# A change to a kernel

A Trainium2 kernel in raw Bass. Each change is traced through the code before it is run; then its result is given, and at the end why.

## The inputs

The reference program's inputs, by name, type and shape:

~~~text
x: float32 [32, 64, 128]
ctx_1024: float32 [32, 1601, 128]
mask_BxS2_bk0: bool [32, 1601]
L0_xattn_ln_x_g: float32 [128]
L0_xattn_ln_x_b: float32 [128]
L0_xattn_ln_l_g: float32 [128]
L0_xattn_ln_l_b: float32 [128]
L0_xattn_Wq: float32 [128, 1024]
L0_xattn_Wkv: float32 [128, 2048]
L0_xattn_Wout: float32 [1024, 128]
L0_xattn_ln_o_g: float32 [128]
L0_xattn_ln_o_b: float32 [128]
L0_attn_Wq: float32 [128, 128]
L0_attn_bq: float32 [128]
L0_attn_Wk: float32 [128, 128]
L0_attn_bk: float32 [128]
L0_attn_Wv: float32 [128, 128]
L0_attn_bv: float32 [128]
L0_attn_Wo: float32 [128, 128]
L0_attn_bo: float32 [128]
L0_attn_slopes: float32 [16]
L0_ffn_clip_x: float32 [1]
L0_ffn_clip_down: float32 [1]
L0_ffn_w_gate: float32 [352, 128]
L0_ffn_w_up: float32 [352, 128]
L0_ffn_w_down: float32 [128, 352]
~~~

## The kernel

This version passes the check below. Parts that the changes do not touch are left out, as marked.

~~~python
from contextlib import ExitStack
import numpy as np
import concourse.bass as bass
from concourse import mybir
F32 = mybir.dt.float32
F16 = mybir.dt.float16
BF16 = mybir.dt.bfloat16
U8 = mybir.dt.uint8
I32 = mybir.dt.int32
ALU = mybir.AluOpType
ACT = mybir.ActivationFunctionType
AX = mybir.AxisListType
B, M, N, D, H, E = 32, 64, 1601, 128, 16, 64
HQ = H * M
PAIRS = B // 2
P = 128
HALF = HQ // 2
LAG = 2
RING = 4
SRING = 2
EPS = 1e-5
AH, AE = 16, 8
FF = 352
FC = [(0, 128), (128, 128), (256, 96)]
TOK = B * M
MAGIC = 12582912.0
QMAX = 127.0
NEG16, NEG32 = -60000.0, -1e30
LATE = dict(scales=4, round=[5, 6], awT=8, fwT=[9, 10], fwdT=11, wdrow=12)
class Plan:
    def __init__(self, first, at):
# ... lines 32 to 37 left out
        self.CTX_DMAS = 3 if self.PAIRED else 2
        self.LAT = 1 if self.PAIRED else 2
        self.steps = []
        for tile in range(self.TILES):
            self.steps += [(tile, None)] if self.PAIRED and tile < 2 else [(tile, 0), (tile, 1)]
        self.STEPS = len(self.steps)
# ... lines 44 to 49 left out
        self.at = at
        self.POOL_LO = [t for t in range(self.STEPS) if t not in at["DVE_LO"]]
    def rows(self, t):
        tile, half = self.steps[t]
        return P if half is None or tile > 1 else (M, self.TAIL)[tile]
    def chunk(self, tile):
        return self.CH - 1 if tile == 1 else tile - 2
    def row_jobs(self, t):
        return [m for m, step in enumerate(self.at["T"]) if step == t]
    def query_jobs(self, t):
        return [j for j, step in enumerate(self.at["Q"]) if step == t]
    def max_jobs(self, t):
        j0 = self.JOB_MAX + sum(u for w, u in self.at["MAX"].items() if w < t)
        return range(j0, j0 + self.at["MAX"].get(t, 0))
WHOLE = Plan(0, dict(
    STATS={14: (0, 5), 15: (5, 9), 16: (9, 13)}, AGGR=17, RSTD=18, XHAT=20, MASK=21,
    T=[0, 1, 2, 3], Q=[4, 5, 6, 7], XT=8, XLO={9: (0, 3), 10: (3, 6), 11: (6, 9), 12: (9, 11), 13: (11, 13)},
    MAX={**{t: 3 for t in range(11, 21)}, 21: 2}, MT=23,
    DVE_LO=[4, 5, 6, 7], RDEN=8, UN=12,
    PROJ=[14, 15, 16, 17], M0=19, P0=19, X1=21, M1=22, P1=23, XH=24, XHT=25, XHT_OUT=26, QKV=27, QKV_OUT=28,
    VBLK=29, KEXP=[30, 31], SC=[34, 36], ALIBI=[35, 37], EXP=40, PT=[41, 43], PT_OUT=[42, 44],
    PV=45, CX=47, CXT=48, CXT_OUT=49, WO=50, X2=51, P2=51, XF=53))
WINDOW = Plan(N - 448, dict(
    STATS={4: (0, 4)}, AGGR=4, RSTD=5, XHAT=6, MASK=6,
    T=[0], Q=[0, 1, 1, 2], XT=2, XLO={3: (0, 4)}, MAX={2: 1, 3: 2, 4: 2, 5: 3}, MT=5,
    DVE_LO=[1, 7], RDEN=3, UN=6,
    PROJ=[8, 9], M0=10, P0=10, X1=11, M1=11, P1=12, XH=13, XHT=14, XHT_OUT=14, QKV=15, QKV_OUT=15,
    VBLK=16, KEXP=[16, 17], SC=[18, 20], ALIBI=[19, 21], EXP=22, PT=[23, 24], PT_OUT=[23, 24],
    PV=25, CX=26, CXT=27, CXT_OUT=27, WO=28, X2=29, P2=30, XF=31))
def program(nc, x, ctx, mask, lnx_g, lnx_b, lnl_g, lnl_b, wq, wkv, wout, lno_g, lno_b,
            a_wq, a_bq, a_wk, a_bk, a_wv, a_bv, a_wo, a_bo, slopes, clip_x, clip_d, w_gate, w_up, w_down, out):
    es = ExitStack()
    with es:
        sb = lambda name, shape, dt: es.enter_context(nc.sbuf_tensor(name, shape, dt))
        def happened(value):
            return not isinstance(value, int) or value > 0
        s_a_hi = es.enter_context(nc.semaphore("a_hi"))
        s_amax_ready = es.enter_context(nc.semaphore("amax_ready"))
        s_consts = es.enter_context(nc.semaphore("consts"))
        s_ctx_moments = es.enter_context(nc.semaphore("ctx_moments"))
        s_ctx_rstd = es.enter_context(nc.semaphore("ctx_rstd"))
        s_ctx_ve = es.enter_context(nc.semaphore("ctx_ve"))
        s_cxT_ready = es.enter_context(nc.semaphore("cxT_ready"))
        s_cx_ready = es.enter_context(nc.semaphore("cx_ready"))
        s_den_loaded = es.enter_context(nc.semaphore("den_loaded"))
        s_den_stored = es.enter_context(nc.semaphore("den_stored"))
        s_diag_ready = es.enter_context(nc.semaphore("diag_ready"))
        s_down_made = es.enter_context(nc.semaphore("down_made"))
        s_dsum_ready = es.enter_context(nc.semaphore("dsum_ready"))
        s_den_col = es.enter_context(nc.semaphore("den_col"))
        s_lnT_loaded = es.enter_context(nc.semaphore("lnT_loaded"))
        s_early_max = es.enter_context(nc.semaphore("early_max"))
        s_early_top = es.enter_context(nc.semaphore("early_top"))
        s_early_ready = es.enter_context(nc.semaphore("early_ready"))
        s_dve_link = es.enter_context(nc.semaphore("dve_link"))
        s_ff_jobs = es.enter_context(nc.semaphore("ff_jobs"))
        s_fwq_ready = es.enter_context(nc.semaphore("fwq_ready"))
        s_gate_made = es.enter_context(nc.semaphore("gate_made"))
        s_h_ready = es.enter_context(nc.semaphore("h_ready"))
        s_h_rounded = es.enter_context(nc.semaphore("h_rounded"))
        s_hmax_row = es.enter_context(nc.semaphore("hmax_row"))
        s_hmax_one = es.enter_context(nc.semaphore("hmax_one"))
        s_hgmax_ready = es.enter_context(nc.semaphore("hgmax_ready"))
        s_hmax_ready = es.enter_context(nc.semaphore("hmax_ready"))
        s_hq_ready = es.enter_context(nc.semaphore("hq_ready"))
        s_hscale_ready = es.enter_context(nc.semaphore("hscale_ready"))
        s_ident = es.enter_context(nc.semaphore("ident"))
        s_ident_cast = es.enter_context(nc.semaphore("ident_cast"))
        s_in_aw = es.enter_context(nc.semaphore("in_aw"))
        s_in_fw = es.enter_context(nc.semaphore("in_fw"))
        s_in_lat = es.enter_context(nc.semaphore("in_lat"))
        s_in_small = es.enter_context(nc.semaphore("in_small"))
        s_in_wq = es.enter_context(nc.semaphore("in_wq"))
        s_in_wkv = es.enter_context(nc.semaphore("in_wkv"))
        s_in_wout = es.enter_context(nc.semaphore("in_wout"))
        s_in_rows = es.enter_context(nc.semaphore("in_rows"))
        s_maps_ready = es.enter_context(nc.semaphore("maps_ready"))
        s_late_made = es.enter_context(nc.semaphore("late_made"))
        s_late_act = es.enter_context(nc.semaphore("late_act"))
        s_late_dve = es.enter_context(nc.semaphore("late_dve"))
        s_jobs_made = es.enter_context(nc.semaphore("jobs_made"))
        s_jobs_taken = es.enter_context(nc.semaphore("jobs_taken"))
        s_kexp_ready = es.enter_context(nc.semaphore("kexp_ready"))
        s_lat_loaded = es.enter_context(nc.semaphore("lat_loaded"))
        s_lat_moments = es.enter_context(nc.semaphore("lat_moments"))
        s_lat_rstd = es.enter_context(nc.semaphore("lat_rstd"))
        s_lat_stored = es.enter_context(nc.semaphore("lat_stored"))
        s_lat_ve = es.enter_context(nc.semaphore("lat_ve"))
        s_lhat_ready = es.enter_context(nc.semaphore("lhat_ready"))
        s_lnT_ready = es.enter_context(nc.semaphore("lnT_ready"))
        s_lt_ready = es.enter_context(nc.semaphore("lt_ready"))
        s_mask32_ready = es.enter_context(nc.semaphore("mask32_ready"))
        s_mask_col = es.enter_context(nc.semaphore("mask_col"))
        s_maskbias_ready = es.enter_context(nc.semaphore("maskbias_ready"))
        s_negm_ready = es.enter_context(nc.semaphore("negm_ready"))
        s_out_stored = es.enter_context(nc.semaphore("out_stored"))
        s_pT_ready = es.enter_context(nc.semaphore("pT_ready"))
        s_pair_done = es.enter_context(nc.semaphore("pair_done"))
        s_moments_a = es.enter_context(nc.semaphore("moments_a"))
        s_moments_b = es.enter_context(nc.semaphore("moments_b"))
        s_rstd_a = es.enter_context(nc.semaphore("rstd_a"))
        s_rstd_b = es.enter_context(nc.semaphore("rstd_b"))
        s_ve_a = es.enter_context(nc.semaphore("ve_a"))
        s_ve_b = es.enter_context(nc.semaphore("ve_b"))
        s_pool_c = es.enter_context(nc.semaphore("pool_c"))
        s_probs_hi_ready = es.enter_context(nc.semaphore("probs_hi_ready"))
        s_probs_lo_dve = es.enter_context(nc.semaphore("probs_lo_dve"))
        s_probs_lo_pool = es.enter_context(nc.semaphore("probs_lo_pool"))
        s_probs_ready = es.enter_context(nc.semaphore("probs_ready"))
        s_qk_hi = es.enter_context(nc.semaphore("qk_hi"))
        s_qk_ready = es.enter_context(nc.semaphore("qk_ready"))
        s_raw_zero = es.enter_context(nc.semaphore("raw_zero"))
        s_rden_ready = es.enter_context(nc.semaphore("rden_ready"))
        s_scores_ready = es.enter_context(nc.semaphore("scores_ready"))
        s_sden_ready = es.enter_context(nc.semaphore("sden_ready"))
        s_attn_a = es.enter_context(nc.semaphore("attn_a"))
        s_attn_b = es.enter_context(nc.semaphore("attn_b"))
        s_self_scores = es.enter_context(nc.semaphore("self_scores"))
        s_setup_act = es.enter_context(nc.semaphore("setup_act"))
        s_setup_dve = es.enter_context(nc.semaphore("setup_dve"))
        s_setup_made = es.enter_context(nc.semaphore("setup_made"))
        s_sgu_ready = es.enter_context(nc.semaphore("sgu_ready"))
        s_shift_loaded = es.enter_context(nc.semaphore("shift_loaded"))
        s_sig_e = es.enter_context(nc.semaphore("sig_e"))
        s_silu_ready = es.enter_context(nc.semaphore("silu_ready"))
        s_smax_ready = es.enter_context(nc.semaphore("smax_ready"))
        s_sprobs_ready = es.enter_context(nc.semaphore("sprobs_ready"))
        s_x1_link = es.enter_context(nc.semaphore("x1_link"))
        s_xf_ready = es.enter_context(nc.semaphore("xf_ready"))
        s_tsc_shifted = es.enter_context(nc.semaphore("tsc_shifted"))
        s_uc_copied = es.enter_context(nc.semaphore("uc_copied"))
        s_ul_copied = es.enter_context(nc.semaphore("ul_copied"))
        s_un_ready = es.enter_context(nc.semaphore("un_ready"))
        s_up_made = es.enter_context(nc.semaphore("up_made"))
        s_values_done = es.enter_context(nc.semaphore("values_done"))
        s_vblk_ready = es.enter_context(nc.semaphore("vblk_ready"))
        s_x1_ready = es.enter_context(nc.semaphore("x1_ready"))
        s_x2_ready = es.enter_context(nc.semaphore("x2_ready"))
        s_x_loaded = es.enter_context(nc.semaphore("x_loaded"))
        s_xhT_ready = es.enter_context(nc.semaphore("xhT_ready"))
        s_xh_ready = es.enter_context(nc.semaphore("xh_ready"))
        s_xhat_ready = es.enter_context(nc.semaphore("xhat_ready"))
        s_xmax_row = es.enter_context(nc.semaphore("xmax_row"))
        s_xmax_one = es.enter_context(nc.semaphore("xmax_one"))
        s_xmax_ready = es.enter_context(nc.semaphore("xmax_ready"))
        s_xqT_ready = es.enter_context(nc.semaphore("xqT_ready"))
        s_xq_ready = es.enter_context(nc.semaphore("xq_ready"))
        s_xt_hi_ready = es.enter_context(nc.semaphore("xt_hi_ready"))
        s_xtT_hi = es.enter_context(nc.semaphore("xtT_hi"))
        s_xt_lo_ready = es.enter_context(nc.semaphore("xt_lo_ready"))
        s_y_ready = es.enter_context(nc.semaphore("y_ready"))
        s_ctx_loaded = [es.enter_context(nc.semaphore(f"ctx_loaded{k}")) for k in range(2)]
        lnT_dram = nc.dram_tensor("lnT_dram", [2, D, TOK], F16).ap()
        ltT_dram = nc.dram_tensor("ltT_dram", [2, D, TOK], F16).ap()
        lt_dram = nc.dram_tensor("lt_dram", [TOK, 2, D], F16).ap()
        den_dram = nc.dram_tensor("den_dram", [2, HQ], F32).ap()
# ... lines 206 to 222 left out
        lnT = sb("lnT", [P, 2, M], F16)
        ltT = sb("ltT", [P, 2, 2, M], F16)
        lt = sb("lt", [P, 2, 2, D], F16)
        st = sb("st", [P, WHOLE.CH, 6], F32)
        mv = sb("mv", [P, WHOLE.CH, 2], F32)
# ... lines 228 to 237 left out
        def words(at, *shape):
            n = int(np.prod(shape))
            v = arena[:, at:at + n]
            if len(shape) == 2:
                v = v.rearrange("p (a b) -> p a b", a=shape[0])
            if len(shape) == 3:
                v = v.rearrange("p (a b c) -> p a b c", a=shape[0], b=shape[1])
            return v
# ... lines 246 to 331 left out
        bank = [es.enter_context(nc.psum_tensor(f"bank{k}", [P, 512], F32)) for k in range(8)]
        ubank, sbank, jbank, abank = bank[0:2], bank[2:4], bank[4:6], bank[6:8]
        SETUP = ([("wq", 0), ("wq", 1), ("early", 0)] + [("wk", k) for k in range(4)] + [("A", k) for k in range(8)]
                 + [("wv", k) for k in range(4)] + [("B", k) for k in range(8)]
                 + [("lnT", k) for k in range(4)] + [("mask", WINDOW), ("mask", WHOLE)] + [("ltT", k) for k in range(4)])
        LAST = {"wq": "act", "wk": "act", "wv": "act", "B": "act", "ltT": "act",
                "early": "dve", "A": "dve", "mask": "dve", "lnT": "dve"}
        def setup_done(kind, k):
            q = SETUP.index((kind, k))
            who = LAST[kind]
            return {"act": s_setup_act, "dve": s_setup_dve}[who], sum(LAST[j] == who for j, _ in SETUP[:q + 1])
        def setup_bank(kind, k):
            return bank[SETUP.index((kind, k)) % 8]
        def setup_made(kind, k):
            return SETUP.index((kind, k)) + 1
        def head_of(hg, c):
            return 2 * (4 * (hg // 2) + c) + hg % 2
        def heads_of(t, k):
            cl, hg = divmod(k, 4)
            return t[:, cl, 8 * (hg // 2) + hg % 2:8 * (hg // 2) + 8:2, :]
        by_head = lambda bk: bk[:, :].rearrange("p (h d) -> p h d", h=4)
        SETUP_ACT = sum(LAST[j] == "act" for j, _ in SETUP)
        SETUP_DVE = sum(LAST[j] == "dve" for j, _ in SETUP)
        def rest_done(plan, b, t, back):
            t -= back
            if t < 0:
                b, t = b - 1, t + plan.STEPS
            if t in plan.at["DVE_LO"]:
                return s_probs_lo_dve, b * len(plan.at["DVE_LO"]) + plan.at["DVE_LO"].index(t) + 1
            return s_probs_lo_pool, b * len(plan.POOL_LO) + plan.POOL_LO.index(t) + 1
        def slot_of(plan, k, t):
            return (k * plan.STEPS + t) % RING
        def background(plan, i, since, s, tail):
            for back in range(2):
                if since > back:
                    tail(plan, i - 1 - back, s + back * 2 * plan.STEPS)
        def drain_pairs(plan, tail):
            for s in range(4 * plan.STEPS):
                if s < 2 * plan.STEPS:
                    tail(plan, PAIRS - 1, s)
                    tail(plan, PAIRS - 2, s + 2 * plan.STEPS)
                else:
                    tail(plan, PAIRS - 1, s)
        block = es.enter_context(nc.Block())
        @block.sync
        def _(sp):
            def load_ctx(plan, b, par):
                mid = plan.FIRST + plan.FULL * P
                sp.dma_start(raw[:, par, 0:plan.FULL, :], ctx[bass.ds(b, 1), plan.FIRST:mid, :].rearrange("o (p c) d -> (o p) c d", c=plan.FULL)).then_inc(s_ctx_loaded[par], 16)
                for half in range(2 if plan.PAIRED else 1):
                    sp.dma_start(raw[M * half:M * half + plan.TAIL, par, plan.FULL, :], ctx[bass.ds(b, 1), mid:N, :].rearrange("o p d -> (o p) d")).then_inc(s_ctx_loaded[par], 16)
            def load_queries(n):
                sp.dma_start(lnT[:, :, :], lnT_dram[:, :, bass.ds(n * M, M)].rearrange("s d q -> d s q")).then_inc(s_lnT_loaded, 16)
            def load_latents(n, par):
                cols_of = bass.ds(n * M, M)
                sp.dma_start(ltT[:, par, :, :], ltT_dram[:, :, cols_of].rearrange("s d q -> d s q")).then_inc(s_lat_loaded, 16)
                for half in range(2):
                    sp.dma_start(lt[M * half:M * half + M, par, :, :], lt_dram[cols_of, :, :]).then_inc(s_lat_loaded, 16)
            def load_rows(plan, n, par):
                sp.wait_ge(s_jobs_made, n * plan.JOBS + plan.JOB_MT)
                sp.dma_start(xtT_h[127:128, par, 0:plan.CH * P], onesrow[:, 0:plan.CH * P]).then_inc(s_shift_loaded, 16)
                sp.wait_ge(s_jobs_taken, n * plan.JOBS + plan.JOBS)
                sp.dma_start(mrow[0:1, :], mT[:, :]).then_inc(s_shift_loaded, 16)
                sp.dma_start(qkc_h[127:128, par, :], mT[:, :]).then_inc(s_shift_loaded, 16)
            def den_rows(b, par):
                sp.wait_ge(s_ul_copied, 2 * b + 2)
                sp.wait_ge(s_uc_copied, 2 * b + 2)
                if happened(b):
                    sp.wait_ge(s_rden_ready, b)
                sp.dma_start(dcol[:, 0, :], u_c[127:128, :]).then_inc(s_den_col, 16)
                sp.dma_start(dcol[:, 1, :], u_l[127:128, par, :]).then_inc(s_den_col, 16)
            def rden_rows(b, par):
                sp.wait_ge(s_rden_ready, b + 1)
                sp.dma_start(den_dram[par, :].rearrange("(p c) -> p c", p=P), rcol[:, :]).then_inc(s_den_stored, 16)
                sp.wait_ge(s_den_stored, 16 * b + 16)
                if happened(b):
                    sp.wait_ge(s_un_ready, b)
                sp.dma_start(rdenb, den_dram[par, :].partition_broadcast(P)).then_inc(s_den_loaded, 16)
            def load_x(p):
                if happened(p):
                    sp.wait_ge(s_x1_ready, p)
                sp.dma_start(xpair[:, :], x[bass.ds(p * 2, 2), :, :].rearrange("b q d -> (b q) d")).then_inc(s_x_loaded, 16)
            sp.dma_start(lat, x.rearrange("(a b) q d -> (b q) a d", b=2)).then_inc(s_in_lat, 16)
            sp.dma_start(wq_sb, wq).then_inc(s_in_wq, 16)
            sp.dma_start(wkv_sb, wkv).then_inc(s_in_wkv, 16)
            sp.dma_start(wout_sb, wout.rearrange("(c p) n -> p c n", p=P)).then_inc(s_in_wout, 16)
            for k, w in (("go", lno_g), ("bo", lno_b), ("abo", a_bo), ("abv", a_bv)):
                sp.dma_start(rows[k][:, :], w.partition_broadcast(P)).then_inc(s_in_rows, 16)
            for k, w in (("bq", a_bq), ("bk", a_bk)):
                sp.dma_start(cols[k][:, :], w.rearrange("(p o) -> p o", o=1)).then_inc(s_in_rows, 16)
            sp.dma_start(slope_row[:, :], slopes.partition_broadcast(P)).then_inc(s_in_rows, 16)
            sp.dma_start(clip_row[:, 0:1], clip_x.partition_broadcast(P)).then_inc(s_in_rows, 16)
            sp.dma_start(clip_row[:, 1:2], clip_d.partition_broadcast(P)).then_inc(s_in_rows, 16)
            def attention(plan):
                sp.wait_ge(s_raw_zero, 1)
                load_ctx(plan, 0, 0)
                load_ctx(plan, 1, 1)
                sp.wait_ge(s_lt_ready, 2)
                sp.dma_start(lt_dram[:, 0, :].rearrange("(a p) d -> p a d", p=P), lt_hi).then_inc(s_lat_stored, 16)
                sp.dma_start(lt_dram[:, 1, :].rearrange("(a p) d -> p a d", p=P), lt_lo).then_inc(s_lat_stored, 16)
                sp.wait_ge(s_lnT_ready, 2)
                sp.dma_start(lnT[:, :, :], lnT_all[:, :, 0:M]).then_inc(s_lnT_loaded, 16)
                sp.wait_ge(s_lnT_ready, 8)
                sp.dma_start(lnT_dram.rearrange("s d q -> d s q"), lnT_all).then_inc(s_lat_stored, 16)
                stored, count = setup_done("ltT", 3)
                sp.wait_ge(stored, count)
                sp.dma_start(ltT_dram.rearrange("s d q -> d s q"), ltT_all).then_inc(s_lat_stored, 16)
                sp.wait_ge(s_lat_stored, 64)
                load_latents(0, 0)
                sp.wait_ge(s_consts, 1)
                sp.wait_ge(s_jobs_made, plan.JOB_Q + 4)
                load_queries(1)
                load_rows(plan, 0, 0)
                sp.wait_ge(s_setup_act, SETUP_ACT)
                sp.wait_ge(s_setup_dve, SETUP_DVE)
                for k, w in enumerate((a_wq, a_wk, a_wv, a_wo)):
                    sp.dma_start(aw[:, k, :], w).then_inc(s_in_aw, 16)
                for g, w in enumerate((w_gate, w_up)):
                    sp.dma_start(fw[:, g, 0:2, :], w[0:256, :].rearrange("(c p) n -> p c n", p=P)).then_inc(s_in_fw, 16)
                    sp.dma_start(fw[0:96, g, 2, :], w[256:FF, :]).then_inc(s_in_fw, 16)
                sp.dma_start(fwd, w_down).then_inc(s_in_fw, 16)
                def body(i, since, last):
                    for k in range(2):
                        b, par = i * 2 + k, k
                        more = not (last and k == 1)
                        if more:
                            sp.wait_ge(s_scores_ready, b * plan.STEPS + 1)
                            load_latents(b + 1, 1 - par)
                        if not last:
                            sp.wait_ge(s_xt_lo_ready, b + 1)
                            load_ctx(plan, b + 2, par)
                        if since or k == 1:
                            den_rows(b - 1, 1 - par)
                        if not last:
                            sp.wait_ge(s_jobs_made, (b + 1) * plan.JOBS + plan.JOB_Q + 4)
                            load_queries(b + 2)
                        if since or k == 1:
                            rden_rows(b - 1, 1 - par)
                        if since and k == 0:
                            load_x(i - 1)
                        if more:
                            load_rows(plan, b + 1, 1 - par)
                body(0, 0, False)
                body(1, 1, False)
                with sp.Fori(2, PAIRS - 1) as i:
                    body(i, 2, False)
                body(PAIRS - 1, 2, True)
                den_rows(B - 1, 1)
                rden_rows(B - 1, 1)
                load_x(PAIRS - 1)
            sp.wait_ge(s_early_ready, 1)
            with sp.If(sp.value_load(early_flag[0:1, 0:1], min_val=0, max_val=1) == 0):
                attention(WINDOW)
            with sp.Else():
                attention(WHOLE)
            for j in range(4):
                sp.wait_ge(s_y_ready, j + 1)
                sp.dma_start(out[8 * j:8 * j + 8, :, :].rearrange("(a b) q d -> (b q) a d", b=2),
                             yout[:, j, :].rearrange("p (a d) -> p a d", a=4)).then_inc(s_out_stored, 16)
            sp.wait_ge(s_out_stored, 64)
        @block.gpsimd
        def _(pool):
            g = nc.gpsimd
            for plan in (WHOLE, WINDOW):
                op = g.memset(raw[:, :, plan.FULL, :], 0.0)
            op.then_inc(s_raw_zero, 1)
            g.memset(ident[:, :], 0.0).then_inc(s_pool_c, 1)
            g.memset(ones[:, :], 1.0)
            g.memset(bmask_tmp[:, :], 1.0)
            g.memset(nhalf[:, :], -0.5).then_inc(s_pool_c, 1)
            pool.wait_ge(s_pool_c, 2)
            g.affine_select(out=ident[:, :], in_=ident[:, :], pattern=[[-1, P]], compare_op=ALU.not_equal,
                            fill=1.0, base=0, channel_multiplier=1).then_inc(s_ident, 1)
            g.affine_select(out=blockmask[:, :], in_=bmask_tmp[:, :], pattern=[[-AE, AH]], compare_op=ALU.is_ge,
                            fill=0.0, base=0, channel_multiplier=1).then_inc(s_pool_c, 1)
            pool.wait_ge(s_pool_c, 3)
            g.affine_select(out=blockmask[:, :], in_=blockmask[:, :], pattern=[[AE, AH]], compare_op=ALU.is_ge,
                            fill=0.0, base=AE - 1, channel_multiplier=-1).then_inc(s_pool_c, 1)
            g.iota(dist[:, :], pattern=[[1, M]], base=0, channel_multiplier=-1, allow_small_or_imprecise_dtypes=True)
# ... lines 511 to 529 left out
            def ahead(plan, n, par, t):
                at, CH = plan.at, plan.CH
                if t == at["RSTD"]:
                    pool.wait_ge(s_ctx_moments, n + 1)
                    g.tensor_tensor(ve[:, 0:CH], mv[:, 0:CH, 1], epsrow[:, 0:CH], ALU.add).then_inc(s_ctx_ve, 1)
                    pool.wait_ge(s_ctx_ve, n + 1)
                    g.tensor_tensor(rstd[:, 0:CH], ve[:, 0:CH], nhalf[:, 0:CH], ALU.pow).then_inc(s_ctx_rstd, 1)
                if t == at["MASK"]:
                    pool.wait_ge(s_xhat_ready, n + 1)
                    g.tensor_copy(raw[:, par, 0:CH, 127:128], mask_row[plan][:, bass.ds(n, 1), :].rearrange("p o c -> p c o")).then_inc(s_mask_col, 1)
            def prep(plan, n, par, t):
                at, CH = plan.at, plan.CH
                if t == at["XT"]:
                    g.tensor_copy(maskbias[:, par, 0:CH], mask_bias[plan][:, bass.ds(n, 1), :].rearrange("p o c -> p (o c)")).then_inc(s_maskbias_ready, 1)
                if t in at["XLO"]:
                    c0, c1 = at["XLO"][t]
                    pool.wait_ge(s_xt_hi_ready, n + 1)
                    op = g.tensor_tensor(xt_l[:, par, c0:c1, 0:127], raw[:, par, c0:c1, 0:127], xt_h[:, par, c0:c1, 0:127], ALU.subtract)
                    if c1 == CH:
                        op.then_inc(s_xt_lo_ready, 1)
            def rest(plan, i, k, t):
                if t in plan.at["DVE_LO"]:
                    return
                gg, r, slot = (i * 2 + k) * plan.STEPS + t, plan.rows(t), slot_of(plan, k, t)
                pool.wait_ge(s_probs_hi_ready, gg + 1)
                g.tensor_tensor(p_l[0:r, slot, :], p32[0:r, slot, :], p_h[0:r, slot, :], ALU.subtract).then_inc(s_probs_lo_pool, 1)
# ... lines 556 to 575 left out
            def attention(plan):
                for t in range(plan.STEPS):
                    ahead(plan, 0, 0, t)
                for t in range(plan.STEPS):
                    prep(plan, 0, 0, t)
                    ahead(plan, 1, 1, t)
                def body(i, since, last):
                    for s in range(2 * plan.STEPS):
                        k, t = divmod(s, plan.STEPS)
                        rest(plan, i, k, t)
                        if not (last and k == 1):
                            prep(plan, i * 2 + k + 1, 1 - k, t)
                        if not last:
                            ahead(plan, i * 2 + k + 2, k, t)
                        background(plan, i, since, s, tail)
# ... lines 591 to 602 left out
        def _(act):
# ... lines 604 to 611 left out
            for kind, k in SETUP:
# ... lines 613 to 618 left out
                if kind == "lnT":
                    act.wait_ge(s_setup_dve, setup_done(kind, k)[1])
                    a.activation(lnT_all[:, 0, 512 * k:512 * k + 512], lnT32[:, k % 2, :], ACT.Copy).then_inc(s_lnT_ready, 1)
                if kind == "ltT":
                    act.wait_ge(s_setup_made, setup_made(kind, k))
                    a.activation(ltT_all[:, k // 2, 1024 * (k % 2):1024 * (k % 2) + 1024], bk[:, :].bitcast(F16), ACT.Copy).then_inc(s_setup_act, 1)
# ... lines 625 to 630 left out
            def late_weights(s):
                if s == 1:
                    act.wait_ge(s_in_rows, 9 * 16)
                    a.activation(sig[:, :], clip_row[:, :], ACT.Exp, scale=-1.0).then_inc(s_sig_e, 1)
                if s == LATE["awT"]:
                    act.wait_ge(s_late_made, 1)
                    a.activation(awT[:, :, :].rearrange("p k d -> p (k d)"), abank[0][:, :], ACT.Copy).then_inc(s_late_act, 1)
            def prep(plan, n, par, t):
# ... lines 639 to 643 left out
                for j in plan.query_jobs(t):
# ... lines 645 to 648 left out
                    else:
                        if j == 2 and happened(n):
                            act.wait_ge(s_scores_ready, (n - 1) * plan.STEPS + plan.LAT)
                        a.activation(qkl_h[:, col], jbank[(plan.JOB_Q + j) % 2][:, :], ACT.Copy).then_inc(s_qk_hi, 1)
            def probs(plan, i, k, t):
                b = i * 2 + k
                gg, tile, r, slot = b * plan.STEPS + t, plan.steps[t][0], plan.rows(t), slot_of(plan, k, t)
                act.wait_ge(s_scores_ready, gg + 1)
                formed, count = rest_done(plan, b, t, RING)
                if happened(count):
                    act.wait_ge(formed, count)
                if t == plan.LAT:
                    act.wait_ge(s_maskbias_ready, b + 1)
                bias = zrow[0:r, :] if tile == 0 else maskbias[0:r, k, plan.chunk(tile):plan.chunk(tile) + 1]
                a.activation(p32[0:r, slot, :], sbank[t % SRING][0:r, :], ACT.Exp, bias=bias).then_inc(s_probs_ready, 1)
            def heads(plan, i, k, t):
                gg, r, slot = (i * 2 + k) * plan.STEPS + t, plan.rows(t), slot_of(plan, k, t)
                act.wait_ge(s_probs_ready, gg + 1)
                if happened(gg - RING + 1):
                    act.wait_ge(s_values_done, gg - RING + 1)
                a.activation(p_h[0:r, slot, :], p32[0:r, slot, :], ACT.Copy).then_inc(s_probs_hi_ready, 1)
            def copy_context_part(plan, b, h):
                act.wait_ge(s_values_done, b * plan.STEPS + plan.STEPS - 1 + h)
                if happened(b):
                    act.wait_ge(s_un_ready, b)
                a.activation(u_c[:, HALF * h:HALF * h + HALF], ubank[h][:, :], ACT.Copy).then_inc(s_uc_copied, 1)
            def copy_latents_part(plan, b, k, h):
                act.wait_ge(s_values_done, b * plan.STEPS + min(h + 1, plan.LAT))
                if happened(b - 1):
                    act.wait_ge(s_un_ready, b - 1)
                a.activation(u_l[:, k, HALF * h:HALF * h + HALF], ubank[h][:, :], ACT.Copy).then_inc(s_ul_copied, 1)
# ... lines 680 to 701 left out
            def attention(plan):
                for t in range(plan.STEPS):
                    prep(plan, 0, 0, t)
                def body(i, since, last):
                    for s in range(2 * plan.STEPS):
                        k, t = divmod(s, plan.STEPS)
# ... lines 708 to 712 left out
                        for h in range(2):
                            if t == LAG + min(h, plan.LAT - 1):
                                copy_latents_part(plan, b, k, h)
                        if not (last and k == 1):
                            prep(plan, b + 1, 1 - k, t)
                        background(plan, i, since, s, tail)
                        if not since:
                            late_weights(s)
                body(0, 0, False)
# ... lines 722 to 753 left out
        def _(pe):
# ... lines 755 to 758 left out
            for q, (kind, k) in enumerate(SETUP):
# ... lines 760 to 784 left out
                if kind == "lnT":
                    pe.wait_ge(s_lhat_ready, 2)
                    for c in range(4):
                        op = nc.tensor.transpose(bk[:, c * P:c * P + P], lat[:, 4 * k + c, :], ident[:, :])
                if kind == "ltT":
                    pe.wait_ge(s_lt_ready, 2)
                    for c in range(8):
# ... lines 792 to 804 left out
                            op = mm(bk[:, c * P:c * P + P], wvF[cl][rws, h // 2, :], wout_sb[rws, h // 2, :], start=True, stop=True)
                op.then_inc(s_setup_made, 1)
            pe.wait_ge(s_setup_act, SETUP_ACT)
            pe.wait_ge(s_setup_dve, SETUP_DVE)
            def late_weights(s):
                if s == LATE["awT"]:
                    pe.wait_ge(s_in_aw, 64)
                    for c in range(4):
                        op = nc.tensor.transpose(abank[0][:, c * P:c * P + P], aw[:, c, :], ident[:, :])
                    op.then_inc(s_late_made, 1)
                if s in LATE["fwT"]:
                    k = LATE["fwT"].index(s)
                    pe.wait_ge(s_fwq_ready, 1)
                    if k == 1:
                        pe.wait_ge(s_late_act, 1)
                    for c, (f0, n) in enumerate(FC):
                        op = nc.tensor.transpose(abank[1 - k][:, :].bitcast(BF16)[:, f0:f0 + n], fwq[0:n, k, c, :], identb[0:n, 0:n])
                    op.then_inc(s_late_made, 1)
                if s == LATE["fwdT"]:
                    pe.wait_ge(s_late_dve, 1)
                    for c, (f0, n) in enumerate(FC):
                        op = nc.tensor.transpose(abank[1][0:n, :].bitcast(BF16)[:, c * P:c * P + P], fwdq[:, f0:f0 + n], identb[:, :])
                    op.then_inc(s_late_made, 1)
                if s == LATE["wdrow"]:
                    pe.wait_ge(s_late_dve, 2)
                    pe.wait_ge(s_diag_ready, 1)
                    mm(abank[0][:, 0:D], ones[:, :], diag, start=True, stop=True).then_inc(s_late_made, 1)
            def job(plan, n, par, j):
                bk, JOBS = jbank[j % 2], plan.JOBS
                before = n * JOBS if j == 0 else n * JOBS + j - 1
                if happened(before):
                    pe.wait_ge(s_jobs_taken, before)
                if j < plan.JOB_Q:
                    if j == 0:
                        pe.wait_ge(s_mask_col, n + 1)
                    for c in range(4 * j, min(4 * j + 4, plan.CH)):
                        op = nc.tensor.transpose(bk[:, (c - 4 * j) * P:(c - 4 * j) * P + P], raw[:, par, c, :], ident[:, :])
                elif j < plan.JOB_MAX:
                    if j == plan.JOB_Q:
                        pe.wait_ge(s_lnT_loaded, 16 * n + 16)
                    cl, hf = divmod(j - plan.JOB_Q, 2)
                    for h in range(8):
                        col, hh = slice(h * M, h * M + M), 8 * hf + h
                        mm(bk[:, col], a_h[:, cl, hh, :], lnT[:, 0, :], start=True, stop=False)
                        mm(bk[:, col], a_h[:, cl, hh, :], lnT[:, 1, :], start=False, stop=False)
                        op = mm(bk[:, col], a_l[:, cl, hh, :], lnT[:, 0, :], start=False, stop=True)
                elif j < plan.JOB_MT:
                    hq_tile, part = divmod(j - plan.JOB_MAX, plan.PARTS)
                    if j == plan.JOB_MAX:
                        pe.wait_ge(s_qk_hi, 4 * n + 4)
                        pe.wait_ge(s_jobs_taken, n * JOBS + plan.JOB_MAX)
                        pe.wait_ge(s_lat_loaded, 48 * n + 48)
                    col = slice(hq_tile * P, hq_tile * P + P)
                    if part < plan.PARTS - 1:
                        op = mm(bk[:, :], qkc_h[:, par, col], xtT_h[:, par, 512 * part:512 * part + 512], start=True, stop=True)
                    else:
                        rest = plan.KEYS - 512 * part
                        mm(bk[:, 0:rest], qkc_h[:, par, col], xtT_h[:, par, 512 * part:plan.KEYS], start=True, stop=True)
                        op = mm(bk[:, rest:rest + M], qkl_h[:, col], ltT[:, par, 0, :], start=True, stop=True)
                else:
                    pe.wait_ge(s_negm_ready, n + 1)
                    op = nc.tensor.transpose(bk[0:8, 0:P], negm[:, :], ident[:, :])
                op.then_inc(s_jobs_made, 1)
            def prep(plan, n, par, t):
                at = plan.at
                for m in plan.row_jobs(t):
                    job(plan, n, par, plan.JOB_T + m)
                for j in plan.query_jobs(t):
                    job(plan, n, par, plan.JOB_Q + j)
                for j in plan.max_jobs(t):
                    job(plan, n, par, j)
                if t == at["MT"]:
                    job(plan, n, par, plan.JOB_MT)
            def scores(plan, i, k, t):
                b = i * 2 + k
                gg, (tile, half) = b * plan.STEPS + t, plan.steps[t]
                bk = sbank[t % SRING]
                if t == 0:
                    pe.wait_ge(s_jobs_taken, b * plan.JOBS + plan.JOBS)
                    pe.wait_ge(s_shift_loaded, 48 * b + 48)
                if happened(gg - SRING + 1):
                    pe.wait_ge(s_probs_ready, gg - SRING + 1)
                r = M if half is None else plan.rows(t)
                parts = [(bk[r * hf:r * hf + r, :] if half is None else bk[0:r, :], slice(HALF * hf, HALF * hf + HALF))
                         for hf in ((0, 1) if half is None else (half,))]
                if tile == 0:
                    keys_h, keys_l, q_h, q_l = ltT[:, k, 0, :], ltT[:, k, 1, :], qkl_h, qkl_l
                else:
                    at = slice(plan.chunk(tile) * P, plan.chunk(tile) * P + r)
                    keys_h, keys_l, q_h, q_l = xtT_h[:, k, at], xtT_l[:, k, at], qkc_h[:, k, :], qkc_l[:, k, :]
                for dst, col in parts:
                    op = mm(dst, keys_h, q_h[:, col], start=True, stop=False)
                for dst, col in parts:
                    op = mm(dst, keys_h, q_l[:, col], start=False, stop=False)
                for dst, col in parts:
                    op = mm(dst, keys_l, q_h[:, col], start=False, stop=tile > 0)
                if tile == 0:
                    for dst, col in parts:
                        op = mm(dst, onesrow[0:1, 0:r], mrow[0:1, col], start=False, stop=True)
                op.then_inc(s_scores_ready, 1)
            def values(plan, b, k, t):
                tile, half = plan.steps[t]
                slot = slot_of(plan, k, t)
                formed, count = rest_done(plan, b, t, 0)
                pe.wait_ge(formed, count)
                halves = (0, 1) if half is None else (half,)
                if tile == 0 and happened(2 * b - 1 + max(halves)):
                    pe.wait_ge(s_uc_copied, 2 * b - 1 + max(halves))
                if tile == 1:
                    pe.wait_ge(s_ul_copied, 2 * b + max(halves) + 1)
                    pe.wait_ge(s_xt_lo_ready, b + 1)
                r = M if half is None else plan.rows(t)
                parts = [(ubank[hf], slice(r * hf, r * hf + r) if half is None else slice(0, r)) for hf in halves]
                c = plan.chunk(tile)
                v_h, v_l = (lt[:, k, 0, :], lt[:, k, 1, :]) if tile == 0 else (xt_h[:, k, c, :], xt_l[:, k, c, :])
                for bk, at in parts:
                    mm(bk[:, :], v_h[at, :], p_h[at, slot, :], start=tile < 2, stop=False)
                for bk, at in parts:
                    mm(bk[:, :], v_l[at, :], p_h[at, slot, :], start=False, stop=False)
                for bk, at in parts:
                    op = mm(bk[:, :], v_h[at, :], p_l[at, slot, :], start=False, stop=tile in (0, plan.TILES - 1))
                op.then_inc(s_values_done, 1)
            def tail(plan, p, s):
                at = plan.at
# ... lines 929 to 943 left out
                if s == at["QKV"]:
# ... lines 945 to 947 left out
                    for k in range(2):
                        for half in range(2):
                            op = mm(abank[0][64 * half:64 * half + 64, (2 + k) * P:(3 + k) * P], xhT[:, k * M:k * M + M], awT[:, 2, :], start=True, stop=True)
                    op.then_inc(s_attn_a, 1)
                if s in at["SC"]:
# ... lines 953 to 984 left out
            def attention(plan):
                for t in range(plan.STEPS):
                    prep(plan, 0, 0, t)
                def body(i, since, last):
                    for s in range(2 * plan.STEPS):
                        k, t = divmod(s, plan.STEPS)
# ... lines 991 to 994 left out
                        elif since or k == 1:
                            values(plan, b - 1, 1 - k, t - LAG + plan.STEPS)
                        if not (last and k == 1):
                            prep(plan, b + 1, 1 - k, t)
                        background(plan, i, since, s, tail)
                        if not since:
                            late_weights(s)
                body(0, 0, False)
# ... lines 1003 to 1049 left out
        def _(dve):
            v = nc.vector
            def link(op):
                link.count += 1
                op.then_inc(s_dve_link, 1)
                dve.wait_ge(s_dve_link, link.count)
            link.count = 0
            dve.wait_ge(s_in_lat, 16)
            def lat_moments():
                for c in range(PAIRS):
                    op = v.bn_stats(sst[:, c, :], lat[:, c, :])
                link(op)
                for c in range(PAIRS):
                    op = v.bn_aggr(smv[:, c, :], sst[:, c, :])
                op.then_inc(s_lat_moments, 1)
            def lat_centred():
                for c in range(PAIRS):
                    op = v.tensor_scalar(lat[:, c, :], lat[:, c, :], smv[:, c, 0:1], srs[:, c:c + 1], ALU.subtract, ALU.mult)
                return op
# ... lines 1069 to 1121 left out
            def round8(dst, src, inv, rws, tmp):
                link(v.tensor_scalar(tmp, src, inv, MAGIC, ALU.mult, ALU.add))
                link(v.tensor_scalar(tmp, tmp, MAGIC, QMAX, ALU.subtract, ALU.min))
                return v.tensor_scalar(dst, tmp, -QMAX - 1.0, None, ALU.max)
# ... lines 1126 to 1184 left out
            def prep(plan, n, par, t):
# ... lines 1186 to 1191 left out
                if t == at["XT"]:
                    dve.wait_ge(s_xhat_ready, n + 1)
                    if happened((n - 1) * plan.STEPS):
                        dve.wait_ge(s_values_done, (n - 1) * plan.STEPS)
                    v.tensor_copy(xt_h[:, par, 0:CH, 0:127], raw[:, par, 0:CH, 0:127]).then_inc(s_xt_hi_ready, 1)
                for j in plan.query_jobs(t):
# ... lines 1198 to 1218 left out
            def ctx_count(plan, n, par):
                return (n - par) * 8 * plan.CTX_DMAS + 16 * plan.CTX_DMAS
            def rest(plan, i, k, t):
                if t in plan.at["DVE_LO"]:
                    gg, r, slot = (i * 2 + k) * plan.STEPS + t, plan.rows(t), slot_of(plan, k, t)
                    dve.wait_ge(s_probs_hi_ready, gg + 1)
                    v.tensor_tensor(p_l[0:r, slot, :], p32[0:r, slot, :], p_h[0:r, slot, :], ALU.subtract).then_inc(s_probs_lo_dve, 1)
# ... lines 1226 to 1241 left out
            def moments(src, r):
                v.bn_stats(sst[:, r, :], src)
                dve.drain()
                return v.bn_aggr(smv[:, r, :], sst[:, r, :])
            def centred(dst, src, r):
                return v.tensor_scalar(dst, src, smv[:, r, 0:1], srs[:, r:r + 1], ALU.subtract, ALU.mult)
            def tail(plan, p, s):
# ... lines 1249 to 1268 left out
                if s == at["VBLK"]:
                    v.tensor_tensor(x1b[:, :], x1[:, :], rows["abo"][:, :], ALU.add)
                    dve.wait_ge(s_qk_ready, p + 1)
                    for half in range(2):
                        rws = slice(64 * half, 64 * half + 64)
                        for k in range(2):
                            src = abank[0][rws, (2 + k) * P:(3 + k) * P].rearrange("p (a b e) -> p a b e", b=2, e=AE)[:, :, half, :]
                            bias = rows["abv"][rws, :].rearrange("p (a b e) -> p a b e", b=2, e=AE)[:, :, half, :]
                            op = v.tensor_tensor(vblk[rws, k, :, 9 * half:9 * half + AE], src, bias, ALU.add)
                    op.then_inc(s_vblk_ready, 1)
                if s in at["ALIBI"]:
# ... lines 1280 to 1307 left out
            def attention(plan):
                for t in range(plan.STEPS):
                    ahead(plan, 0, 0, t)
                for t in range(plan.STEPS):
                    prep(plan, 0, 0, t)
                    ahead(plan, 1, 1, t)
                def body(i, since, last):
                    for s in range(2 * plan.STEPS):
                        k, t = divmod(s, plan.STEPS)
                        b = i * 2 + k
                        rest(plan, i, k, t)
                        if not (last and k == 1):
                            prep(plan, b + 1, 1 - k, t)
                        if not last:
                            ahead(plan, b + 2, k, t)
                        if k == 1:
# ... lines 1324 to 1326 left out
                        background(plan, i, since, s, tail)
                        if not since:
                            late_weights(s)
                body(0, 0, False)
# ... lines 1331 to 1386 left out
_INS = ["x", "ctx_1024", "mask_BxS2_bk0", "L0_xattn_ln_x_g", "L0_xattn_ln_x_b", "L0_xattn_ln_l_g", "L0_xattn_ln_l_b",
# ... lines 1388 to 1390 left out
def kernel(**inputs):
    import concourse.bacc as bacc
    from concourse.bass_utils import run_bass_kernel_spmd
    nc = bacc.Bacc("TRN2", target_bir_lowering=False, num_devices=1)
    arrays, args = {}, []
    for name in _INS:
        a = np.ascontiguousarray(inputs[name])
        arrays[f"in_{name}"] = a
        args.append(nc.dram_tensor(f"in_{name}", a.shape, mybir.dt.from_np(a.dtype), kind="ExternalInput").ap())
    out = nc.dram_tensor("out", (B, M, D), F32, kind="ExternalOutput").ap()
    program(nc, *args, out)
    return run_bass_kernel_spmd(nc, [arrays], core_ids=[0]).results[0]["out"]
~~~

## The check

Each version is built for the chip and then run in the instruction-level simulator with its race detector on. The run must end, and the outputs must be finite and agree with the reference within bounds. A version can fail by a data race, a semaphore race, a deadlock, NaN or inf, wrong values, a read of memory that it has not written, or a refusal by the build. The simulator fills memory that was never written with NaN and refuses most reads of bytes that still belong to an earlier tile.

## Change 1, to the kernel above

~~~diff
--- before.py
+++ after.py
@@ -130,7 +130,7 @@
         s_jobs_made = es.enter_context(nc.semaphore("jobs_made"))
         s_jobs_taken = es.enter_context(nc.semaphore("jobs_taken"))
         s_kexp_ready = es.enter_context(nc.semaphore("kexp_ready"))
-        s_lat_loaded = es.enter_context(nc.semaphore("lat_loaded"))
+        s_lat_loaded = [es.enter_context(nc.semaphore(f"lat_loaded{k}")) for k in range(2)]
         s_lat_moments = es.enter_context(nc.semaphore("lat_moments"))
         s_lat_rstd = es.enter_context(nc.semaphore("lat_rstd"))
         s_lat_stored = es.enter_context(nc.semaphore("lat_stored"))
@@ -384,9 +384,9 @@
                 sp.dma_start(lnT[:, :, :], lnT_dram[:, :, bass.ds(n * M, M)].rearrange("s d q -> d s q")).then_inc(s_lnT_loaded, 16)
             def load_latents(n, par):
                 cols_of = bass.ds(n * M, M)
-                sp.dma_start(ltT[:, par, :, :], ltT_dram[:, :, cols_of].rearrange("s d q -> d s q")).then_inc(s_lat_loaded, 16)
+                sp.dma_start(ltT[:, par, :, :], ltT_dram[:, :, cols_of].rearrange("s d q -> d s q")).then_inc(s_lat_loaded[par], 16)
                 for half in range(2):
-                    sp.dma_start(lt[M * half:M * half + M, par, :, :], lt_dram[cols_of, :, :]).then_inc(s_lat_loaded, 16)
+                    sp.dma_start(lt[M * half:M * half + M, par, :, :], lt_dram[cols_of, :, :]).then_inc(s_lat_loaded[par], 16)
             def load_rows(plan, n, par):
                 sp.wait_ge(s_jobs_made, n * plan.JOBS + plan.JOB_MT)
                 sp.dma_start(xtT_h[127:128, par, 0:plan.CH * P], onesrow[:, 0:plan.CH * P]).then_inc(s_shift_loaded, 16)
@@ -438,6 +438,7 @@
                 sp.dma_start(ltT_dram.rearrange("s d q -> d s q"), ltT_all).then_inc(s_lat_stored, 16)
                 sp.wait_ge(s_lat_stored, 64)
                 load_latents(0, 0)
+                load_latents(1, 1)
                 sp.wait_ge(s_consts, 1)
                 sp.wait_ge(s_jobs_made, plan.JOB_Q + 4)
                 load_queries(1)
@@ -454,9 +455,9 @@
                     for k in range(2):
                         b, par = i * 2 + k, k
                         more = not (last and k == 1)
-                        if more:
-                            sp.wait_ge(s_scores_ready, b * plan.STEPS + 1)
-                            load_latents(b + 1, 1 - par)
+                        if not last:
+                            sp.wait_ge(s_values_done, b * plan.STEPS + plan.LAT)
+                            load_latents(b + 2, par)
                         if not last:
                             sp.wait_ge(s_xt_lo_ready, b + 1)
                             load_ctx(plan, b + 2, par)
@@ -853,7 +854,7 @@
                     if j == plan.JOB_MAX:
                         pe.wait_ge(s_qk_hi, 4 * n + 4)
                         pe.wait_ge(s_jobs_taken, n * JOBS + plan.JOB_MAX)
-                        pe.wait_ge(s_lat_loaded, 48 * n + 48)
+                        pe.wait_ge(s_lat_loaded[par], (n - par) * 24 + 48)
                     col = slice(hq_tile * P, hq_tile * P + P)
                     if part < plan.PARTS - 1:
                         op = mm(bk[:, :], qkc_h[:, par, col], xtT_h[:, par, 512 * part:512 * part + 512], start=True, stop=True)
~~~

### Trace

1. The diff in order.
 - Declaration: `s_lat_loaded` becomes a list of two semaphores, one per buffer half.
 - `load_latents`: its three DMAs (one into `ltT[:, par]`, two into `lt[..., par]`) increment `s_lat_loaded[par]`.
 - `attention` on SP: `load_latents(1, 1)` is added after `load_latents(0, 0)`.
 - SP `body`: the guard `more` becomes `not last`, the wait on `s_scores_ready` at `b * STEPS + 1` becomes one on `s_values_done` at `b * STEPS + LAT`, and the load becomes `(b + 2, par)` instead of `(b + 1, 1 - par)`.
 - PE `job`: at `JOB_MAX` the wait becomes `s_lat_loaded[par] >= (n - par) * 24 + 48`.

2. Is every batch loaded once, into the right half? The preamble loads 0 into half 0 and 1 into half 1. Pair 0 (b=0,1) loads 2 and 3, pair 1 loads 4 and 5, and pair 14 (the last trip of `Fori(2, PAIRS - 1)`) loads 30 and 31. Pair 15 loads nothing. The parity of b+2 is that of b, and `par = k`. Batches 0 to 31 are covered, and no `bass.ds` offset goes beyond 31*64.

3. Do the counts match? Each load adds 3*16 = 48 to its own semaphore. Batch n is load number (n - par)/2 + 1 on it, so the full value is (n - par)*24 + 48. For n=0, par 0: 48. For n=1, par 1: 48. For n=2: 96. For n=17, par 1: 16*24+48 = 432, the ninth load. For n=31: 768, the sixteenth. PE calls `prep(plan, b + 1, 1 - k, t)`: at k=0, n=2i+1 with par 1; at k=1, n=2i+2 with par 0. The difference is even both times. An expression of the same form stands in `ctx_count`.

4. Can two loads be in flight on one semaphore, so that a partial sum meets the wait? The Trainium skill warns of exactly this for DMAs sharing a semaphore. Load b+2 is issued only after `s_values_done >= b*STEPS + LAT`. PE reached that increment after passing its own wait for batch b at `JOB_MAX`, in the preceding prep. The earlier 48 had therefore all arrived and been waited for. In the preamble, loads 0 and 1 are both in flight, but on separate semaphores. With the old single semaphore they would have mixed; the split removes that.

5. Does load b+2 overwrite `ltT[:, par]` while it is being read? The printed readers are the last max part of batch b (`ltT[:, par, 0, :]`) and `scores` for tile 0 (`ltT[:, k, 0/1, :]`). The max jobs finish before the scores of batch b start. WINDOW is paired: tile 0 is step 0 only and LAT=1. WHOLE has tile 0 in steps 0 and 1 and LAT=2. PE issues the scores of a step at least LAG=2 steps before its values, and values waits for low probabilities formed from those scores. The skill states that matmuls complete in program order. `values_done` at b*STEPS+LAT therefore follows both score steps.

6. Does it overwrite `lt[:, par]` too early? `values` reads `lt[:, k, ...]` when tile == 0, for t < LAT. Each step adds one to `s_values_done` on its last matmul. Count b*STEPS+1 (WINDOW, STEPS 8) or b*STEPS+2 (WHOLE, STEPS 28) means every tile-0 read of batch b is done. For b=0 in WHOLE the value is 2; for b=1 it is 30. The old scores wait would not have covered this buffer, since its values come later. The stronger wait does.

7. Are the sources written before the added `load_latents(1, 1)`? It reads columns 64..127 of `ltT_dram` and the same rows of `lt_dram`. `sp.wait_ge(s_lat_stored, 64)` stands before it and covers all four stores: two of `lt_dram`, one of `lnT_dram`, one of `ltT_dram`. The destinations are separate `sb` tensors, and the printed lines show no other user of half 1.

8. Does the later SP wait make a cycle? In SP iteration b it holds back `load_ctx(b+2)`, `den_rows(b-1)`, `load_queries(b+2)`, `rden_rows(b-1)`, `load_x` and `load_rows(b+1)`. The question is whether `values(b, LAT-1)`, at PE step 2 (WINDOW) or 3 (WHOLE), needs any of those.
 - Scores of b need `s_shift_loaded >= 48b+48`, which is `load_rows(b)` from iteration b-1 or the preamble.
 - WINDOW query jobs for n=b+1 at t=0 to 2 need `lnT_loaded` for b+1, loaded in iteration b-1; for b=0 it is `load_queries(1)` in the preamble.
 - T jobs for b+1 need `s_mask_col`, hence context b+1, loaded in iteration b-1.
 - `values` on tile 0 needs `s_uc_copied` up to 2b. `copy_context_part` for b-1 needs `un_ready` b-1, that is `rden_rows(b-2)`, issued in iteration b-1.
 None is held back.

9. Do the other engines stop before letting PE reach that step? DVE in WINDOW needs the denominators of b-1 at RDEN=3, and new context at STATS t=4. Values step 0 needs the Pool low part of t=0, since `DVE_LO` is [1, 7]. DVE's t=2 work (XT) waits for `values_done` of b*STEPS, which is the previous batch. In WHOLE, RDEN is 8 and STATS starts at 14, both beyond 3; T jobs at t=0 to 3 need no taker later than those steps. SP is released in time. `load_x` is wanted at s=11 (WINDOW) or 21 (WHOLE), after k=0's RDEN at 3 or 8, so it stays ahead. Parts of the ACT and DVE bodies are left out and are not guessed at.

10. Does PE's wait for the latents of b+1 still finish? It comes at WINDOW t=2 or WHOLE t=11 of body b. That load is now issued in SP iteration b-1, behind values of b-1, which precede it in PE order. For b+1=1 it is the preamble. For n=0 the preamble load precedes `wait_ge(s_jobs_made, plan.JOB_Q + 4)`, so PE's initial prep also gets it.

11. What leaned on the removed wait? In pair 15, k=0, SP no longer waits for the scores of 30 before `load_rows(31)`, which rewrites `mrow`. `load_rows` itself waits for `s_jobs_made` through `JOB_MT` of 31 and all its jobs taken. WINDOW MT is t=5 and WHOLE MT is 23, both after tile-0 scores at t=0/1 on the same in-order matmul stream. `den_rows` and `rden_rows` there carry their own waits on copies, `s_rden_ready` and `s_un_ready`. The reuse stays ordered.

12. Resources: one more semaphore, and the printed list is below the 256 on the core, of which some are reserved. No SBUF or PSUM is added. DMA shapes are unchanged, and no printed line still uses `s_lat_loaded` without an index.

13. Weighing: counts, halves and reuse all close. The riskiest new access is the DMA into `lt[:, par]` for b+2 beside tile-0 values of b; `sp.wait_ge(s_values_done, b * plan.STEPS + plan.LAT)` closes it. The remaining doubt is a hidden wait in the omitted bodies that would make a cycle with the later SP wait. The forecast is a pass.

Verdict before the run: it passes the check (chance of passing: 91 in 100).

### Result

The version passed the check.

## Why change 1 passed

A near version failed with a semaphore race:

~~~text
SemaphoreRace: PE (I-5084) waits for semaphore $147 lat_loaded >= 48, which can be met by SP (I-94) (incremented it to 16), SP (I-95) (incremented it to 32), SP (I-96) (incremented it to 48) and also by SP (I-97) (incremented it to 64), SP (I-98) (incremented it to 80), SP (I-99) (incremented it to 96): on hardware the wait may pass after either.
~~~

From that version to this one:

~~~diff
--- before.py
+++ after.py
@@ -131,5 +131,5 @@
         s_jobs_taken = es.enter_context(nc.semaphore("jobs_taken"))
         s_kexp_ready = es.enter_context(nc.semaphore("kexp_ready"))
-        s_lat_loaded = es.enter_context(nc.semaphore("lat_loaded"))
+        s_lat_loaded = [es.enter_context(nc.semaphore(f"lat_loaded{k}")) for k in range(2)]
         s_lat_moments = es.enter_context(nc.semaphore("lat_moments"))
         s_lat_rstd = es.enter_context(nc.semaphore("lat_rstd"))
@@ -385,7 +385,7 @@
             def load_latents(n, par):
                 cols_of = bass.ds(n * M, M)
-                sp.dma_start(ltT[:, par, :, :], ltT_dram[:, :, cols_of].rearrange("s d q -> d s q")).then_inc(s_lat_loaded, 16)
+                sp.dma_start(ltT[:, par, :, :], ltT_dram[:, :, cols_of].rearrange("s d q -> d s q")).then_inc(s_lat_loaded[par], 16)
                 for half in range(2):
-                    sp.dma_start(lt[M * half:M * half + M, par, :, :], lt_dram[cols_of, :, :]).then_inc(s_lat_loaded, 16)
+                    sp.dma_start(lt[M * half:M * half + M, par, :, :], lt_dram[cols_of, :, :]).then_inc(s_lat_loaded[par], 16)
             def load_rows(plan, n, par):
                 sp.wait_ge(s_jobs_made, n * plan.JOBS + plan.JOB_MT)
@@ -855,5 +855,5 @@
                         pe.wait_ge(s_qk_hi, 4 * n + 4)
                         pe.wait_ge(s_jobs_taken, n * JOBS + plan.JOB_MAX)
-                        pe.wait_ge(s_lat_loaded, 48 * n + 48)
+                        pe.wait_ge(s_lat_loaded[par], (n - par) * 24 + 48)
                     col = slice(hq_tile * P, hq_tile * P + P)
                     if part < plan.PARTS - 1:
~~~

The version holds because each half of the latent buffers has its own semaphore. `load_latents(0, 0)` and `load_latents(1, 1)` are now issued with no wait between them, six DMAs of 16 each. In the near version all six raise `lat_loaded` (I-94 to I-99, up to 96) and PE waits for 48 for batch 0. Any 48 would satisfy it, batch 1's included, so batch 0's data need not have landed. The message states this, and the Trainium skill gives the same hazard for two DMAs in flight on one semaphore.

With `then_inc(s_lat_loaded[par], 16)` and `pe.wait_ge(s_lat_loaded[par], (n - par) * 24 + 48)`, only batch 0's three DMAs can make the first 48. Later loads of one half stay apart because load b+2 waits for `s_values_done` at `b * plan.STEPS + plan.LAT`, which PE reaches only after its own full-count wait for batch b. That same wait keeps the DMA off `lt[:, par]` and `ltT[:, par]` while batch b's tile-0 scores and values read them.

In the original kernel one semaphore sufficed: load b+1 followed `s_scores_ready` at `b * plan.STEPS + 1`, so PE had already waited for all of batch b's 48. The rule comes from the message and the skill.

The trace in hindsight. Step 4 decided it: it names the two preamble loads in flight, and that "the split removes that". The counts recompute: 48, 96, 432 and 768 for n = 0, 2, 17 and 31. Step 11 is false at "waits for `s_jobs_made` through `JOB_MT` of 31": the value `n * plan.JOBS + plan.JOB_MT` is reached by the jobs before `JOB_MT`. What covers that transpose before `mrow` is rewritten is the next wait, `s_jobs_taken` at `n * plan.JOBS + plan.JOBS`, so the conclusion stands. Step 9 rested partly on left-out ACT and DVE lines and said so. The pass settles, for the simulated run, the doubt about a hidden wait making a cycle; it settles nothing about the chip.

To carry over. When a change prefetches a second batch by DMA before the first batch's completion is waited for, and a wait counts the first batch alone, check that the two batches raise different semaphores, and that each semaphore's next load is issued only after the consumer's full-count wait for the previous one, or after all the increments that this wait counts.
